# A change to a kernel

A Trainium2 kernel in raw Bass. Each change is traced through the code before it is run; then its result is given, and at the end why.

## The inputs

From the reference program:

~~~python
kernel_name = 'mk_decoder_preln_d2_seqx_r4_6f22cf'
~~~

The reference program's inputs, by name, type and shape:

~~~text
x: float32 [2, 512, 512]
ctx_2048: float32 [2, 1024, 512]
L0_attn_W_in: float32 [2048, 512]
L0_attn_conv_w: float32 [1024, 1024]
L0_attn_W_x: float32 [160, 1024]
L0_attn_W_dt: float32 [1024, 128]
L0_attn_b_dt: float32 [1024]
L0_attn_D: float32 [1024]
L0_attn_W_out: float32 [512, 1024]
L0_xattn_wq: float32 [512, 512]
L0_xattn_bq: float32 [512]
L0_xattn_wkv: float32 [1024, 512]
L0_xattn_bkv: float32 [1024]
L0_xattn_wp: float32 [512, 512]
L0_xattn_bp: float32 [512]
L0_ffn_sw1: float32 [256, 512]
L0_ffn_swg: float32 [256, 512]
L0_ffn_sw2: float32 [512, 256]
L0_ffn_rw1: float32 [16, 256, 128]
L0_ffn_rwg: float32 [16, 256, 128]
L0_ffn_rw2: float32 [16, 128, 256]
L0_ffn_Wg: float32 [16, 512]
L0_ffn_Wdown: float32 [128, 512]
L0_ffn_Wup: float32 [512, 128]
L0_ffn_biases: float32 [16]
L1_attn_qkv_w: float32 [6144, 512]
L1_attn_out_w: float32 [512, 2048]
L1_attn_gate_w: float32 [2048, 512]
L1_attn_norm_w: float32 [2048]
L1_xattn_Wq: float32 [512, 512]
L1_xattn_Wg: float32 [512, 512]
L1_xattn_bg: float32 [512]
L1_xattn_Wkv: float32 [1024, 512]
L1_xattn_Wo: float32 [512, 512]
L1_ffn_gate_w: float32 [2048, 512]
L1_ffn_up_w: float32 [2048, 512]
L1_ffn_down_w: float32 [512, 2048]
~~~

## The kernel

This version passes the check below. Parts that the changes do not touch are left out, as marked.

~~~python
import numpy as np
import concourse.bass as bass
from concourse import mybir
# ... lines 4 to 9 stand in the diff
P = 128
TOK, DM = 1024, 512
TT, KD = TOK // P, DM // P
BANK = 512
CTX = 2048
class Core:
    def __init__(self, nc, dram, out):
        self.nc, self.dram, self.out = nc, dram, out
        self.base = -(-nc.sbuf_base // 64) * 64
        self.x = self.at("x", [P, TT, DM], F32, 0)
        self.xF = self.at("xF", [P, KD, TOK], F32, 16)
        self.xn = self.at("xn", [P, TT, DM], F32, 32)
        self.ident = self.at("ident", [P, P], F32, 48)
        self.identb = self.at("identb", [P, P], BF16, 48.5)
# ... lines 24 to 29 left out
        self.ps = nc.alloc_psum_tensor("ps", [P, 8, BANK], F32)
    def at(self, name, shape, dt, kb):
        off = self.base + int(kb * 1024)
        return self.nc.alloc_sbuf_tensor_at(name, shape, dt, offset=off)
    def sem(self, name):
        s = self.nc.alloc_semaphore(name)
        self.stage_sems.append(s)
        return s
def tiled(ap):
    return ap.rearrange("(k p) n -> p k n", p=P)
def load_constants(c):
# ... lines 41 to 43 left out
    with nc.Block() as block:
        @block.sync
        def _(sp):
            sp.dma_start(c.x[:], tiled(c.dram["x"])).then_inc(loaded, 16)
            sp.dma_start(c.ident[:], c.dram["c_ident"]).then_inc(loaded, 16)
            sp.wait_ge(loaded, 32)
        @block.gpsimd
        def _(pool):
            nc.gpsimd.memset(c.neg_half[:], -0.5)
        @block.vector
        def _(dve):
            dve.wait_ge(loaded, 32)
            nc.vector.tensor_copy(c.identb[:], c.ident[:]).then_inc(identb_ready, 1)
            dve.wait_ge(identb_ready, 1)
# ... lines 58 to 60 left out
def layernorm_dve(c, tag, aggr_done, rstd_done, normed):
# ... lines 62 to 69 left out
    nc.vector.tensor_scalar(c.var_eps[:], c.mv[:, :, 1], 1e-5, None, ALU.add).then_inc(aggr_done, 1)
    dve.wait_ge(rstd_done, 1)
    for t in range(TT):
        nc.vector.tensor_scalar(c.xn[:, t, :], c.x[:, t, :], c.mv[:, t, 0:1], c.rstd[:, t:t + 1],
                                ALU.subtract, ALU.mult).then_inc(normed, 1)
def norm_and_transpose(c, tag, extra_pe=None, extra_act=None):
    nc = c.nc
    normed, turned = c.sem(f"{tag}_normed"), c.sem(f"{tag}_turned")
    moved_act, moved_dve = c.sem(f"{tag}_moved_act"), c.sem(f"{tag}_moved_dve")
    aggr_done, rstd_done = c.sem(f"{tag}_aggr_done"), c.sem(f"{tag}_rstd_done")
    with nc.Block() as block:
        @block.gpsimd
        def _(pool):
            rstd_pool(c, aggr_done, rstd_done)
        @block.vector
        def _(dve):
            layernorm_dve(c, tag, aggr_done, rstd_done, normed)
            for t in range(1, TT, 2):
                dve.wait_ge(turned, t + 1)
                nc.vector.tensor_copy(c.xF[:, :, t * P:(t + 1) * P],
                                      c.ps[:, t, :].rearrange("p (k t) -> p k t", k=KD)).then_inc(moved_dve, 1)
            dve.wait_ge(moved_dve, TT // 2)
        @block.scalar
        def _(act):
            for t in range(0, TT, 2):
                act.wait_ge(turned, t + 1)
                nc.scalar.activation(c.xF[:, :, t * P:(t + 1) * P],
                                     c.ps[:, t, :].rearrange("p (k t) -> p k t", k=KD), ACT.Copy).then_inc(moved_act, 1)
            act.wait_ge(moved_act, TT // 2)
        @block.tensor
        def _(pe):
            for t in range(TT):
                pe.wait_ge(normed, t + 1)
                for k in range(KD):
                    last = nc.tensor.transpose(c.ps[:, t, k * P:(k + 1) * P], c.xn[:, t, k * P:(k + 1) * P], c.ident[:])
                last.then_inc(turned, 1)
def turn_normed(c, tag):
    nc = c.nc
    turned = c.sem(f"{tag}_turned")
    moved_act, moved_dve = c.sem(f"{tag}_moved_act"), c.sem(f"{tag}_moved_dve")
    with nc.Block() as block:
        @block.vector
        def _(dve):
            for t in range(1, TT, 2):
                dve.wait_ge(turned, t + 1)
                nc.vector.tensor_copy(c.xF[:, :, t * P:(t + 1) * P],
                                      c.ps[:, t, :].rearrange("p (k t) -> p k t", k=KD)).then_inc(moved_dve, 1)
        @block.scalar
        def _(act):
            for t in range(0, TT, 2):
                act.wait_ge(turned, t + 1)
                nc.scalar.activation(c.xF[:, :, t * P:(t + 1) * P],
                                     c.ps[:, t, :].rearrange("p (k t) -> p k t", k=KD), ACT.Copy).then_inc(moved_act, 1)
        @block.tensor
        def _(pe):
            for t in range(TT):
                for k in range(KD):
                    last = nc.tensor.transpose(c.ps[:, t, k * P:(k + 1) * P], c.xn[:, t, k * P:(k + 1) * P], c.ident[:])
                last.then_inc(turned, 1)
def mixer(c):
    nc = c.nc
    INTER = 1024
# ... lines 132 to 135 left out
    wpT = c.at("a_wpT", [P, KD, INTER], F32, 116)
    woutT = c.at("a_woutT", [P, KI, DM], F32, 132)
    g = c.at("a_g", [P, KI, TOK], F32, 148)
# ... lines 139 to 142 left out
    with nc.Block() as block:
        @block.sync
        def _(sp):
            sp.dma_start(winx[:], tiled(c.dram["winx"])).then_inc(in_x, 16)
            for h in range(2):
                sp.dma_start(convT[:, :, h * BANK:(h + 1) * BANK],
                             tiled(c.dram["convT"])[:, :, h * BANK:(h + 1) * BANK]).then_inc(in_conv[h], 16)
            sp.dma_start(winzT[:], tiled(c.dram["winzT"])).then_inc(in_rest, 16)
            sp.dma_start(woutT[:], tiled(c.dram["woutT"])).then_inc(in_rest, 16)
            sp.dma_start(Dv[:], c.dram["Dv"]).then_inc(in_rest, 16)
    fused, fused_moved = c.sem("a_fused"), c.sem("a_fused_moved")
    with nc.Block() as block:
        @block.tensor
        def _(pe):
            pe.wait_ge(in_x, 16)
            for n in range(2):
                pe.wait_ge(in_conv[n], 16)
                for m in range(KD):
                    for k in range(KI):
                        last = nc.tensor.matmul(c.ps[:, n * KD + m, :], winx[:, k, m * P:(m + 1) * P],
                                                convT[:, k, n * BANK:(n + 1) * BANK], start=k == 0, stop=k == KI - 1)
                    last.then_inc(fused, 1)
        @block.scalar
        def _(act):
            for j in range(2 * KD):
                n, m = j // KD, j % KD
                act.wait_ge(fused, j + 1)
                nc.scalar.activation(wpT[:, m, n * BANK:(n + 1) * BANK], c.ps[:, j, :], ACT.Copy).then_inc(fused_moved, 1)
            act.wait_ge(fused_moved, 2 * KD)
# ... lines 172 to 175 left out
    with nc.Block() as block:
        @block.tensor
        def _(pe):
            pe.wait_ge(in_rest, 48)
            for j, (n, m) in enumerate(JOBS):
                tok = slice(n * BANK, (n + 1) * BANK)
                if j >= 2:
                    pe.wait_ge(silu_done, j - 1)
                for k in range(KD):
                    last = nc.tensor.matmul(c.ps[:, j % 2, :], winzT[:, k, m * P:(m + 1) * P], c.xF[:, k, tok],
# ... lines 186 to 189 left out
                for k in range(KD):
                    last = nc.tensor.matmul(c.ps[:, 2 + j % 2, :], wpT[:, k, m * P:(m + 1) * P], c.xF[:, k, tok],
# ... lines 192 to 202 left out
        def _(act):
            for j, (n, m) in enumerate(JOBS):
                act.wait_ge(z_done, j + 1)
                if j >= 2:
                    act.wait_ge(g_done, j - 1)
                nc.scalar.activation(sz[:, j % 2, :], c.ps[:, j % 2, :], ACT.Silu).then_inc(silu_done, 1)
        @block.vector
        def _(dve):
            for j, (n, m) in enumerate(JOBS):
                dve.wait_ge(y_done, j + 1)
                dve.wait_ge(silu_done, j + 1)
                nc.vector.scalar_tensor_tensor(g[:, m, n * BANK:(n + 1) * BANK], c.ps[:, 2 + j % 2, :], Dv[:, m:m + 1],
                                               sz[:, j % 2, :], ALU.mult, ALU.mult).then_inc(g_done, 1)
            for t in range(TT):
                dve.wait_ge(out_done, t + 1)
                nc.vector.tensor_tensor(c.x[:, t, :], c.ps[:, 4 + t % 4, :], c.x[:, t, :], ALU.add).then_inc(added, 1)
            dve.wait_ge(added, TT)
ROUND = 1.5 * 2.0 ** 23
def int8_rows(c, tag, src, ints, scale, n, start=None):
    nc, dve = c.nc, c.nc.vector
    step = c.sem(f"{tag}_step")
    inv = c.at(f"{tag}_inv", [P, n], F32, 50.5)
    nc.vector.tensor_reduce(scale[:], src[:], AX.X, ALU.max, apply_absolute_value=True).then_inc(step, 1)
    dve.wait_ge(step, 1)
    nc.vector.tensor_scalar(scale[:], scale[:], 1.0 / 127.0, 1e-8, ALU.mult, ALU.max).then_inc(step, 1)
    dve.wait_ge(step, 2)
    nc.vector.reciprocal(inv[:], scale[:]).then_inc(step, 1)
    dve.wait_ge(step, 3)
    for j in range(n):
        nc.vector.tensor_scalar(src[:, j, :], src[:, j, :], inv[:, j:j + 1], ROUND, ALU.mult, ALU.add).then_inc(step, 1)
    for j in range(n):
        dve.wait_ge(step, 4 + j)
        last = nc.vector.tensor_scalar(ints[:, j, :], src[:, j, :], -ROUND, None, ALU.add)
    return last
def cross_attention(c):
# ... lines 238 to 275 stand in the diff
    with nc.Block() as block:
        @block.sync
        def _(sp):
            sp.dma_start(wkT[:], tiled(c.dram["b_wkT"])).then_inc(in_k, 16)
            for n in range(4):
                sp.dma_start(ctxT[:, :, n * BANK:(n + 1) * BANK],
                             tiled(c.dram["ctxT"])[:, :, n * BANK:(n + 1) * BANK]).then_inc(in_ctx[n], 16)
            sp.dma_start(wvT[:], tiled(c.dram["b_wvT"])).then_inc(in_v, 16)
            sp.dma_start(wq[:], tiled(c.dram["b_wq"])).then_inc(in_wq, 16)
            sp.dma_start(wp[:], tiled(c.dram["b_wp"])).then_inc(in_wq, 16)
            sp.dma_start(bq[:], c.dram["b_bq"]).then_inc(in_b, 16)
            sp.dma_start(bk[:], c.dram["b_bk"]).then_inc(in_b, 16)
            sp.dma_start(bv[:], c.dram["b_bv"].partition_broadcast(P)).then_inc(in_b, 16)
            sp.dma_start(bp[:], c.dram["b_bp"].partition_broadcast(P)).then_inc(in_b, 16)
    k_done, k_moved, v_done, v_moved = (c.sem(f"b_{n}") for n in ("k_done", "k_moved", "v_done", "v_moved"))
    normed, aggr_done, rstd_done = c.sem("b_normed"), c.sem("b_aggr_done"), c.sem("b_rstd_done")
    with nc.Block() as block:
        @block.tensor
        def _(pe):
            pe.wait_ge(in_k, 16)
            for n in range(4):
                pe.wait_ge(in_ctx[n], 16)
                for m in range(KD):
# ... lines 299 to 301 left out
                    for k in range(KD):
                        last = nc.tensor.matmul(c.ps[:, j % 4, :], wkT[:, k, m * P:(m + 1) * P],
                                                ctxT[:, k, n * BANK:(n + 1) * BANK], start=k == 0, stop=k == KD - 1)
                    last.then_inc(k_done, 1)
            pe.wait_ge(in_v, 16)
            for j in range(CTX // P):
                if j >= 4:
                    pe.wait_ge(v_moved, j - 3)
                for k in range(KD):
                    last = nc.tensor.matmul(c.ps[:, 4 + j % 4, :], ctxT[:, k, j * P:(j + 1) * P], wvT[:, k, :],
                                            start=k == 0, stop=k == KD - 1)
                last.then_inc(v_done, 1)
        @block.scalar
        def _(act):
            act.wait_ge(in_b, 64)
            for j in range(4 * KD):
                n, m = j // KD, j % KD
                act.wait_ge(k_done, j + 1)
                nc.scalar.activation(KF[:, m, n * BANK:(n + 1) * BANK], c.ps[:, j % 4, :], ACT.Identity,
# ... lines 321 to 326 stand in the diff
            layernorm_dve(c, "b", aggr_done, rstd_done, normed)
            dve.wait_ge(normed, TT)
            int8_rows(c, "b_x8", c.xn, xq, sx, TT)
            dve.wait_ge(in_wq, 32)
            int8_rows(c, "b_wq8", wq, wq_int, swq, KD)
            int8_rows(c, "b_wp8", wp, wp_int, swp, KD)
            dve.wait_ge(in_b, 64)
            for t in range(TT):
# ... lines 335 to 341 stand in the diff
               + [(xq, xqF, t) for t in range(TT)])
    def turn_target(j):
        _, dst, m = SOURCES[j]
        return dst[:, :, m * P:(m + 1) * P]
    def turned_bank(j):
        return c.ps[:, j % 4, 0:BANK // 2].bitcast(BF16).rearrange("p (k t) -> p k t", k=KD)
    with nc.Block() as block:
        @block.tensor
        def _(pe):
            for j, (src, _, m) in enumerate(SOURCES):
                if j >= 4 and j % 2 == 0:
                    pe.wait_ge(turned_act, (j - 4) // 2 + 1)
                elif j >= 4:
# ... lines 355 to 357 left out
                last.then_inc(turned, 1)
            for t in range(TT):
                last = nc.tensor.matmul(c.ps[:, 4 + t // 4, t % 4 * P:(t % 4 + 1) * P],
                                        sx[:, t:t + 1].to_broadcast([P, P]), c.ident[:], start=True, stop=True)
            last.then_inc(spread, 1)
            for m in range(KD):
                last = nc.tensor.matmul(c.ps[:, 6, m * P:(m + 1) * P],
                                        swp[:, m:m + 1].to_broadcast([P, P]), c.ident[:], start=True, stop=True)
            last.then_inc(spread, 1)
        @block.scalar
        def _(act):
            for j in range(0, len(SOURCES), 2):
                act.wait_ge(turned, j + 1)
                nc.scalar.activation(turn_target(j), turned_bank(j), ACT.Copy).then_inc(turned_act, 1)
            act.wait_ge(spread, 1)
            nc.scalar.activation(sx_row[:].rearrange("p (a n) -> p a n", a=2), c.ps[:, 4:6, :], ACT.Copy)
            act.wait_ge(spread, 2)
            nc.scalar.activation(swp_row[:], c.ps[:, 6, :], ACT.Copy).then_inc(spread_moved, 1)
        @block.vector
        def _(dve):
            for j in range(1, len(SOURCES), 2):
                dve.wait_ge(turned, j + 1)
                nc.vector.tensor_copy(turn_target(j), turned_bank(j)).then_inc(turned_dve, 1)
    q_done, q_scaled, q_ready = c.sem("b_q_done"), c.sem("b_q_scaled"), c.sem("b_q_ready")
    with nc.Block() as block:
        @block.tensor
        def _(pe):
            for j in range(2 * KD):
                n, m = j // KD, j % KD
                for k in range(KD):
                    last = nc.tensor.matmul(c.ps[:, j, :], wqT[:, k, m * P:(m + 1) * P],
                                            xqF[:, k, n * BANK:(n + 1) * BANK], start=k == 0, stop=k == KD - 1)
                last.then_inc(q_done, 1)
        @block.vector
        def _(dve):
            for j in range(2 * KD):
                n, m = j // KD, j % KD
                dve.wait_ge(q_done, j + 1)
                if j >= 2:
                    dve.wait_ge(q_ready, j - 1)
                nc.vector.scalar_tensor_tensor(q_raw[:, j % 2, :], c.ps[:, j, :], swq[:, m:m + 1],
                                               sx_row[:, n * BANK:(n + 1) * BANK], ALU.mult, ALU.mult).then_inc(q_scaled, 1)
        @block.gpsimd
        def _(pool):
            for j in range(2 * KD):
                n, m = j // KD, j % KD
# ... lines 404 to 503 stand in the diff
        @block.tensor
        def _(pe):
            for t in range(TT + 1):
                if t < TT:
                    if t >= 4:
                        pe.wait_ge(oturned_moved, t - 3)
                    for k in range(KD):
                        last = nc.tensor.transpose(obank(t)[:, k, :], oq[:, t, k * P:(k + 1) * P], c.identb[:])
                    last.then_inc(oturned, 1)
                if t >= 1:
                    t0 = t - 1
                    pe.wait_ge(oturned_moved, t0 + 1)
                    if t0 >= 4:
                        pe.wait_ge(out_scaled, t0 - 3)
                    for k in range(KD):
                        last = nc.tensor.matmul(c.ps[:, 4 + t0 % 4, :], oqF[:, k, t0 * P:(t0 + 1) * P], wpT[:, k, :],
# ... lines 520 to 522 left out
        def _(act):
            for t in range(TT):
                act.wait_ge(oturned, t + 1)
                nc.scalar.activation(oqF[:, :, t * P:(t + 1) * P], obank(t), ACT.Copy).then_inc(oturned_moved, 1)
        @block.vector
        def _(dve):
            for t in range(TT):
                dve.wait_ge(out_done, t + 1)
                if t >= 2:
                    dve.wait_ge(added, t - 1)
                nc.vector.scalar_tensor_tensor(tmp[:, t % 2, :], c.ps[:, 4 + t % 4, :], so[:, t:t + 1], swp_row[:],
                                               ALU.mult, ALU.mult).then_inc(out_scaled, 1)
        @block.gpsimd
        def _(pool):
            for t in range(TT):
                pool.wait_ge(out_scaled, t + 1)
                nc.gpsimd.tensor_tensor(c.x[:, t, :], c.x[:, t, :], tmp[:, t % 2, :], ALU.add).then_inc(added, 1)
def experts(c):
    nc = c.nc
    E, LAT, HID, SCALE = 16, 128, 256, 2.5
# ... lines 543 to 549 left out
    bias = c.at("c_bias", [P, E], F32, 68.5)
# ... lines 551 to 553 left out
    sF = c.at("c_sF", [P, KH, TOK], F32, 120)
    xlF = c.at("c_xlF", [P, TOK], F32, 128)
    acc = c.at("c_acc", [P, TT, LAT], F32, 132)
    accF = c.at("c_accF", [P, TOK], F32, 136)
    hF = c.at("c_hF", [P, 2, KH, TOK], F32, 140)
# ... lines 559 to 567 left out
    with nc.Block() as block:
        @block.sync
        def _(sp):
# ... lines 571 to 576 left out
            sp.dma_start(bias[:], c.dram["c_bias"].partition_broadcast(P)).then_inc(in_s, 16)
# ... lines 578 to 583 left out
    step = c.sem("c_step")
    JOBS = [(n, m) for n in range(2) for m in range(KH)]
    with nc.Block() as block:
        @block.tensor
        def _(pe):
# ... lines 589 to 599 left out
            for j, (n, m) in enumerate(JOBS):
                for bank, wT, freed, done in ((j % 2, sgT, relu_done, sg_done), (2 + j % 2, s1T, sh_done, s1_done)):
# ... lines 602 to 606 left out
                    last.then_inc(done, 1)
        @block.scalar
        def _(act):
            act.wait_ge(logit_done, 1)
            nc.scalar.activation(prob[:].rearrange("p t e -> p (t e)"), c.ps[:, 6, 0:TT * E], ACT.Sigmoid).then_inc(prob_done, 1)
            for n in range(2):
                act.wait_ge(lat_done, n + 1)
                nc.scalar.activation(xlF[:, n * BANK:(n + 1) * BANK], c.ps[:, 4 + n, :], ACT.Copy).then_inc(lat_moved, 1)
# ... lines 615 to 622 left out
        def _(dve):
            done = [0]
            def chained(ins):
                done[0] += 1
                ins.then_inc(step, 1)
                dve.wait_ge(step, done[0])
# ... lines 629 to 642 left out
            for j, (n, m) in enumerate(JOBS):
                dve.wait_ge(sq_done, j + 1)
                dve.wait_ge(s1_done, j + 1)
                nc.vector.tensor_tensor(sF[:, m, n * BANK:(n + 1) * BANK], c.ps[:, 2 + j % 2, :], sq[:, j % 2, :],
                                        ALU.mult).then_inc(sh_done, 1)
# ... lines 648 to 651 left out
    with nc.Block() as block:
        @block.tensor
        def _(pe):
            pe.wait_ge(in_r1, 32)
            pe.wait_ge(in_r2, 16)
            def up(e):
                for i in range(PER):
                    j = e * PER + i
                    _, n, m = UP[j]
                    for bank, wT, freed, done in ((j % 2, rgT, r_done, g_done), (2 + j % 2, r1T, h_done, a_done)):
                        if j >= 2:
                            pe.wait_ge(freed, j - 1)
                        nc.tensor.matmul(c.ps[:, bank, :], wT[:, e, m * P:(m + 1) * P], xlF[:, n * BANK:(n + 1) * BANK],
                                         start=True, stop=True).then_inc(done, 1)
# ... lines 666 to 682 left out
        def _(act):
            for j, (e, n, m) in enumerate(UP):
                act.wait_ge(g_done, j + 1)
                nc.scalar.activation(relu[:, j % 2, :], c.ps[:, j % 2, :], ACT.Relu).then_inc(r_done, 1)
                act.wait_ge(r_done, j + 1)
                if j >= 2:
                    act.wait_ge(h_done, j - 1)
                nc.scalar.activation(sq[:, j % 2, :], relu[:, j % 2, :], ACT.Square).then_inc(q_done, 1)
        @block.vector
        def _(dve):
            def hidden(e):
                if e >= 2:
                    dve.wait_ge(y_done, 2 * (e - 1))
                for i in range(PER):
# ... lines 697 to 700 left out
                    nc.vector.tensor_tensor(hF[:, e % 2, m, n * BANK:(n + 1) * BANK], c.ps[:, 2 + j % 2, :], sq[:, j % 2, :],
                                            ALU.mult).then_inc(h_done, 1)
# ... lines 703 to 720 left out
    with nc.Block() as block:
# ... lines 722 to 737 left out
        def _(act):
            for n in range(2):
                act.wait_ge(a_turned, n + 1)
                nc.scalar.activation(accF[:, n * BANK:(n + 1) * BANK], c.ps[:, n, :], ACT.Copy).then_inc(a_moved, 1)
        @block.vector
        def _(dve):
            for t in range(TT):
                dve.wait_ge(out_done, t + 1)
                nc.vector.tensor_tensor(c.x[:, t, :], c.ps[:, 4 + t % 4, :], c.x[:, t, :], ALU.add).then_inc(added, 1)
def linear_attention(c):
    nc = c.nc
    H, D = 32, 64
    PAIRS, GP = H // 2, 4
    G, CH = PAIRS // GP, TT // 2
    F = H * D
    at = 52.0
# ... lines 754 to 760 left out
    wq = take("wq", [P, 2, KD, P], F32, 4)
# ... lines 762 to 765 left out
    qF = take("qF", [P, 2, TOK], F32, 8)
# ... lines 767 to 783 left out
    normed, turned = c.sem("d_ln_n"), None
    a_done, a_moved = c.sem("d_a_done"), c.sem("d_a_moved")
    proj_done, proj_moved = c.sem("d_proj_done"), c.sem("d_proj_moved")
    t_done, t_moved = c.sem("d_t_done"), c.sem("d_t_moved")
# ... lines 788 to 790 left out
    step, zeroed = c.sem("d_step"), c.sem("d_zeroed")
# ... lines 792 to 797 left out
        def _(sp):
            sp.dma_start(kdec[:], c.dram["d_kdec"]).then_inc(in_c, 16)
            sp.dma_start(bdec[:], c.dram["d_bdec"]).then_inc(in_c, 16)
            sp.dma_start(nw[:], c.dram["d_nw"]).then_inc(in_c, 16)
    norm_and_transpose(c, "d_ln")
    with nc.Block() as block:
# ... lines 804 to 820 left out
        def _(pe):
# ... lines 822 to 844 left out
            def products(p):
                pe.wait_ge(proj_moved, first_job(p) + 4)
                for i in range(4):
                    b, hh = i // 2, i % 2
                    j, rows = a_jobs(p) + i, slice(hh * D, (hh + 1) * D)
                    if j >= 2:
                        pe.wait_ge(a_moved, j - 1)
                    for ch in range(CH):
                        tok = slice((b * CH + ch) * P, (b * CH + ch + 1) * P)
# ... lines 854 to 856 left out
            def turn_keys(p):
                for b in range(2):
# ... lines 859 to 863 left out
                    last.then_inc(t_done, 1)
            def updates(p):
                pe.wait_ge(t_moved, 2 * (p + 1))
# ... lines 867 to 918 left out
        def _(act):
            def pair(p):
                j = first_job(p)
                for i in range(6):
                    act.wait_ge(proj_done, j + i + 1)
                    tok = slice(i % 2 * BANK, (i % 2 + 1) * BANK)
# ... lines 925 to 928 left out
                    if i == 2 and p >= 2:
                        act.wait_ge(t_done, 2 * (p - 1))
# ... lines 931 to 935 left out
                    else:
                        nc.scalar.activation(ga[:, p % (2 * GP), tok], src, ACT.Sigmoid).then_inc(proj_moved, 1)
# ... lines 938 to 959 left out
        def _(pool):
            nc.gpsimd.memset(sqsum[:], 0.0).then_inc(zeroed, 1)
            pool.wait_ge(zeroed, 1)
            for p in range(PAIRS):
# ... lines 964 to 968 left out
                for n in range(2):
                    pool.wait_ge(proj_moved, first_job(p) + n + 1)
                    tok = slice(n * BANK, (n + 1) * BANK)
                    nc.gpsimd.tensor_tensor(qD[:, p % 2, tok].rearrange("p (c i) -> p c i", i=P),
                                            qF[:, p % 2, tok].rearrange("p (c i) -> p c i", i=P),
                                            qdec[:, g % 2, p % GP, :].unsqueeze(1).to_broadcast([P, CH, P]),
                                            ALU.mult).then_inc(qd_done, 1)
                for b in range(2):
# ... lines 977 to 979 left out
                    tok = slice(b * BANK, (b + 1) * BANK)
                    nc.gpsimd.tensor_tensor(sqsum[:, tok], sqsum[:, tok], sq[:, b, :], ALU.add).then_inc(sqsum_done, 1)
        @block.vector
        def _(dve):
# ... lines 984 to 988 left out
            def mask_products(p):
# ... lines 990 to 992 left out
                for i in range(4):
# ... lines 994 to 998 left out
                    nc.vector.tensor_tensor(A[:, b, hh, :, :], c.ps[:, 2 + j % 2, :].rearrange("p (c i) -> p c i", i=P),
                                            mask[:, g % 2, h, :].unsqueeze(1).to_broadcast([P, CH, P]),
                                            ALU.mult).then_inc(a_moved, 1)
            def decay_keys(p):
                if p >= 2:
                    dve.wait_ge(u_done, p - 1)
                for b in range(2):
                    dve.wait_ge(t_done, 2 * p + b + 1)
                    nc.vector.tensor_tensor(kT[:, p % 2, b * CH:(b + 1) * CH, :].rearrange("p c (h d) -> p c h d", h=2),
                                            c.ps[:, 4 + b, :].rearrange("p (c h d) -> p c h d", c=CH, h=2),
                                            kdec[:, 2 * p:2 * p + 2].unsqueeze(1).unsqueeze(3).to_broadcast([P, CH, 2, D]),
                                            ALU.mult).then_inc(t_moved, 1)
            def states(p):
# ... lines 1012 to 1014 left out
                for ch in range(CH - 1):
                    for hh in range(2):
                        rows, cols = slice(hh * D, (hh + 1) * D), slice(hh * D, (hh + 1) * D)
# ... lines 1018 to 1029 left out
            def gate(p):
                for b in range(2):
                    tok = slice(b * BANK, (b + 1) * BANK)
                    dve.wait_ge(sq_done, 2 * p + b + 1)
                    nc.vector.scalar_tensor_tensor(ga[:, p % (2 * GP), tok], c.ps[:, 6 + b, :], nw[:, p:p + 1],
                                                   ga[:, p % (2 * GP), tok], ALU.mult, ALU.mult).then_inc(ga_done, 1)
            def add_outputs(g):
                for t in range(TT):
# ... lines 1038 to 1041 left out
                    else:
                        nc.vector.tensor_tensor(y[:, t, :], c.ps[:, 2 + j % 2, :], y[:, t, :], ALU.add).then_inc(a_moved, 1)
# ... lines 1044 to 1051 left out
    with nc.Block() as block:
        @block.tensor
        def _(pe):
            for t in range(TT):
                last = nc.tensor.matmul(c.ps[:, 0, t:t + 1], sqsum[:, t * P:(t + 1) * P], ones[:], start=True, stop=True)
            last.then_inc(sum_done, 1)
        @block.vector
        def _(dve):
            dve.wait_ge(sum_done, 1)
            nc.vector.tensor_scalar(c.var_eps[:], c.ps[:, 0, 0:TT], 1.0 / F, 1e-5, ALU.mult, ALU.add).then_inc(ms_done, 1)
            dve.wait_ge(rs_done, 1)
            for t in range(TT):
                nc.vector.scalar_tensor_tensor(c.x[:, t, :], y[:, t, :], ms[:, t:t + 1], c.x[:, t, :], ALU.mult, ALU.add)
        @block.gpsimd
        def _(pool):
            pool.wait_ge(ms_done, 1)
            nc.gpsimd.tensor_tensor(ms[:], c.var_eps[:], c.neg_half[:], ALU.pow).then_inc(rs_done, 1)
def gated_cross_attention(c):
    nc = c.nc
    H, DH, KEYS = 16, 32, 1024
    ST = CTX // P
    W = P + 1
    ctxT = c.at("e_ctxT", [P, KD, CTX], F32, 52)
    qF = c.at("e_qF", [P, KD, TOK], F32, 52)
# ... lines 1076 to 1078 left out
    wkT = c.at("e_wkT", [P, KD, DM], F32, 149)
    wvT = c.at("e_wvT", [P, KD, DM], F32, 157)
    wqT = c.at("e_wqT", [P, KD, DM], F32, 165)
# ... lines 1082 to 1094 left out
    with nc.Block() as block:
        @block.sync
        def _(sp):
            sp.dma_start(wkT[:], tiled(c.dram["e_wkT"])).then_inc(in_k, 16)
            for n in range(4):
                sp.dma_start(ctxT[:, :, n * BANK:(n + 1) * BANK],
                             tiled(c.dram["ctxT"])[:, :, n * BANK:(n + 1) * BANK]).then_inc(in_ctx[n], 16)
# ... lines 1102 to 1109 left out
    v_done, v_ready, ones_set = c.sem("e_v_done"), c.sem("e_v_ready"), c.sem("e_ones_set")
# ... lines 1111 to 1138 left out
        def _(pool):
            nc.gpsimd.memset(v[:, :, :, P:W], 1.0)
            rstd_pool(c, aggr_done, rstd_done)
        @block.vector
        def _(dve):
            layernorm_dve(c, "e", aggr_done, rstd_done, normed)
            for j in range(ST):
                dve.wait_ge(k_exp, j + 1)
                nc.vector.scalar_tensor_tensor(kf[:, j, :], c.ps[:, j % 4, :], 0.0, ex[:, j % 2, :],
                                               ALU.max, ALU.add).then_inc(k_ready, 1)
# ... lines 1149 to 1153 left out
    with nc.Block() as block:
        @block.sync
        def _(sp):
            sp.dma_start(headsT[:], c.dram["e_headsT"]).then_inc(in_h, 16)
            sp.wait_ge(in_h, 16)
# ... lines 1159 to 1184 left out
        def _(act):
# ... lines 1186 to 1193 left out
            for j, (n, m) in enumerate(JOBS):
                act.wait_ge(g_done, j + 1)
                nc.scalar.activation(gF[:, m, n * BANK:(n + 1) * BANK], c.ps[:, 6 + j % 2, :], ACT.Sigmoid,
                                     bias=bg[:, m:m + 1]).then_inc(g_ready, 1)
# ... lines 1198 to 1214 left out
    with nc.Block() as block:
# ... lines 1216 to 1239 left out
        def _(dve):
# ... lines 1241 to 1245 left out
            for j, (b, m) in enumerate(JOBS):
                tok = slice(b * BANK, (b + 1) * BANK)
# ... lines 1248 to 1265 left out
    chained(nc.vector.tensor_reduce(scale, blocks, AX.X, ALU.max, apply_absolute_value=True))
# ... lines 1267 to 1274 left out
def mx_feed_forward(c):
    nc = c.nc
    INTER = 2048
# ... lines 1278 to 1288 left out
    step = c.sem("f_step")
# ... lines 1290 to 1292 left out
    done = [0]
# ... lines 1294 to 1306 left out
        def _(pool):
            rstd_pool(c, aggr_done, rstd_done)
# ... lines 1309 to 1421 left out
        def _(sp):
            sp.dma_start(tiled(c.out), c.x[:]).then_inc(stored, 16)
            sp.wait_ge(stored, 16)
# ... lines 1425 to 1490 left out
~~~

## The check

Each version is built for the chip and then run in the instruction-level simulator with its race detector on. The run must end, and the outputs must be finite and agree with the reference within bounds. A version can fail by a data race, a semaphore race, a deadlock, NaN or inf, wrong values, a read of memory that it has not written, or a refusal by the build. The simulator fills memory that was never written with NaN and refuses most reads of bytes that still belong to an earlier tile.

## Change 1, to the kernel above

~~~diff
--- before.py
+++ after.py
@@ -4,6 +4,7 @@
 F32 = mybir.dt.float32
 BF16 = mybir.dt.bfloat16
 U32 = mybir.dt.uint32
+F32R = mybir.dt.float32r
 ALU = mybir.AluOpType
 ACT = mybir.ActivationFunctionType
 AX = mybir.AxisListType
@@ -238,38 +239,41 @@
     nc = c.nc
     H, DH, KEYS = 16, 32, 1024
     KT = KEYS // P
-    ctxT = c.at("b_ctxT", [P, KD, CTX], F32, 52)
-    KF = c.at("b_KF", [P, KD, CTX], F32, 84)
-    V = c.at("b_V", [P, CTX // P, DM], F32, 116)
-    wq = c.at("b_wq", [P, KD, DM], F32, 148)
-    wp = c.at("b_wp", [P, KD, DM], F32, 156)
-    qF = c.at("b_qF", [P, KD, TOK], F32, 148)
-    o = c.at("b_o", [P, TT, DM], F32, 164)
-    wkT = c.at("b_wkT", [P, KD, DM], F32, 180)
-    wvT = c.at("b_wvT", [P, KD, DM], F32, 188)
-    wqT = c.at("b_wqT", [P, KD, DM], BF16, 196)
-    wpT = c.at("b_wpT", [P, KD, DM], BF16, 200)
-    bv = c.at("b_bv", [P, DM], F32, 204)
-    wq_int = c.at("b_wq_int", [P, KD, DM], BF16, 164)
-    wp_int = c.at("b_wp_int", [P, KD, DM], BF16, 168)
-    xq = c.at("b_xq", [P, TT, DM], BF16, 172)
-    xqF = c.at("b_xqF", [P, KD, TOK], BF16, 16)
-    sx_row = c.at("b_sx_row", [P, TOK], F32, 24)
-    swp_row = c.at("b_swp_row", [P, DM], F32, 28)
-    q_raw = c.at("b_q_raw", [P, 2, BANK], F32, 52)
-    pr = c.at("b_pr", [P, 2, KEYS], F32, 56)
-    prT = c.at("b_prT", [P, 2, KT, P], F32, 64)
-    oq = c.at("b_oq", [P, TT, DM], BF16, 52)
-    oqF = c.at("b_oqF", [P, KD, TOK], BF16, 60)
+    KF = c.at("b_KF", [P, KD, CTX], F32, 52)
+    V = c.at("b_V", [P, CTX // P, H, DH + 1], F32, 84)
+    wpT = c.at("b_wpT", [P, KD, DM], BF16, 117)
+    bv = c.at("b_bv", [P, DM], F32, 121)
+    swp_row = c.at("b_swp_row", [P, DM], F32, 121)
+    wqT = c.at("b_wqT", [P, KD, DM], BF16, 123)
+    wq_int = c.at("b_wq_int", [P, KD, DM], BF16, 127)
+    wp_int = c.at("b_wp_int", [P, KD, DM], BF16, 131)
+    xq = c.at("b_xq", [P, TT, DM], BF16, 135)
+    wkT = c.at("b_wkT", [P, KD, DM], F32, 143)
+    wvT = c.at("b_wvT", [P, KD, DM], F32, 151)
+    wq = c.at("b_wq", [P, KD, DM], F32, 159)
+    wp = c.at("b_wp", [P, KD, DM], F32, 167)
+    ctxT = c.at("b_ctxT", [P, KD, CTX], F32, 175)
+    xqF = c.at("b_xqF", [P, KD, TOK], BF16, 143)
+    sx_row = c.at("b_sx_row", [P, TOK], F32, 151)
+    q_raw = c.at("b_q_raw", [P, 2, BANK], F32, 155)
+    qF = c.at("b_qF", [P, KD, TOK], F32, 16)
+    o = c.at("b_o", [P, TT, DM], F32, 32)
+    kS = c.at("b_kS", [P, 2, 4, KEYS], F32R, 123)
+    qS = c.at("b_qS", [P, 2, 4, BANK], F32R, 155)
+    k_parts = c.at("b_k_parts", [P, 2, 2, KEYS], F32R, 171)
+    q_parts = c.at("b_q_parts", [P, 2, 2, BANK], F32R, 187)
+    prT = c.at("b_prT", [P, 4, BANK], F32, 195)
+    nm = c.at("b_nm", [P, 2, 16], F32, 203)
+    nm_parts = c.at("b_nm_parts", [16, 2, 2, P], F32R, 203.5)
+    oinv = c.at("b_oinv", [P, 2, 4], F32, 205.5)
+    oq = c.at("b_oq", [P, TT, DM], BF16, 123)
+    oqF = c.at("b_oqF", [P, KD, TOK], BF16, 131)
     bq = c.at("b_bq", [P, KD], F32, 50.0625)
     bk = c.at("b_bk", [P, KD], F32, 50.125)
     sx = c.at("b_sx", [P, TT], F32, 50.1875)
     swq = c.at("b_swq", [P, KD], F32, 50.25)
     swp = c.at("b_swp", [P, KD], F32, 50.3125)
     so = c.at("b_so", [P, TT], F32, 50.375)
-    nmax = c.at("b_nmax", [P, 2], F32, 50.4375)
-    rsum = c.at("b_rsum", [P, 2, H], F32, 50.625)
-    rinv = c.at("b_rinv", [P, 2, H], F32, 50.75)
     bp = c.at("b_bp", [P, DM], F32, 30)
     in_k, in_v, in_wq, in_b = c.sem("b_in_k"), c.sem("b_in_v"), c.sem("b_in_wq"), c.sem("b_in_b")
     in_ctx = [c.sem(f"b_in_ctx{n}") for n in range(4)]
@@ -321,6 +325,7 @@
                                      bias=bk[:, m:m + 1]).then_inc(k_moved, 1)
         @block.gpsimd
         def _(pool):
+            nc.gpsimd.memset(V[:, :, :, DH:DH + 1], 1.0)
             rstd_pool(c, aggr_done, rstd_done)
         @block.vector
         def _(dve):
@@ -335,7 +340,8 @@
                 nc.vector.tensor_tensor(c.x[:, t, :], c.x[:, t, :], bp[:], ALU.add)
             for j in range(CTX // P):
                 dve.wait_ge(v_done, j + 1)
-                nc.vector.tensor_tensor(V[:, j, :], c.ps[:, 4 + j % 4, :], bv[:], ALU.add).then_inc(v_moved, 1)
+                nc.vector.tensor_tensor(V[:, j, :, 0:DH], c.ps[:, 4 + j % 4, :].rearrange("p (h d) -> p h d", h=H),
+                                        bv[:].rearrange("p (h d) -> p h d", h=H), ALU.add).then_inc(v_moved, 1)
     turned, turned_act, turned_dve = c.sem("b_turned"), c.sem("b_turned_act"), c.sem("b_turned_dve")
     spread, spread_moved = c.sem("b_spread"), c.sem("b_spread_moved")
     SOURCES = ([(wq_int, wqT, m) for m in range(KD)] + [(wp_int, wpT, m) for m in range(KD)]
@@ -404,100 +410,166 @@
                 pool.wait_ge(q_scaled, j + 1)
                 nc.gpsimd.tensor_scalar(qF[:, m, n * BANK:(n + 1) * BANK], q_raw[:, j % 2, :], bq[:, m:m + 1],
                                         DH ** -0.5, ALU.add, ALU.mult).then_inc(q_ready, 1)
-    UNITS = [(b, t, h) for b in range(2) for t in range(TT // 2) for h in range(H)]
-    s_done, max_done, exp_done = c.sem("b_s_done"), c.sem("b_max_done"), c.sem("b_exp_done")
-    t_done = [c.sem(f"b_t_done{i}") for i in range(2)]
-    t_moved = [c.sem(f"b_t_moved{i}") for i in range(2)]
-    pv_done, o_ready, inv_done = c.sem("b_pv_done"), c.sem("b_o_ready"), c.sem("b_inv_done")
-    with nc.Block() as block:
-        @block.tensor
-        def _(pe):
-            def scores(u):
-                b, t, h = UNITS[u]
-                rows, tok = slice(h % 4 * DH, (h % 4 + 1) * DH), slice((4 * b + t) * P, (4 * b + t + 1) * P)
-                if u >= 2:
-                    pe.wait_ge(exp_done, u - 1)
+    GROUPS = [(b, f) for b in range(2) for f in range(KD)]
+    NG, QT = len(GROUPS), BANK // P
+    STEPS, UNITS = 4 * KT, 4 * QT
+    UNIT_AT = [i for i in range(STEPS) if i % 4 != 3][:UNITS]
+    TURN_AT = 3 * KT - 1
+    in_st = [[c.sem(f"b_in_st{i}{h}") for h in range(4)] for i in range(2)]
+    in_rows = [c.sem(f"b_in_rows{i}") for i in range(2)]
+    split_done, s_done, max_done = c.sem("b_split_done"), c.sem("b_s_done"), c.sem("b_max_done")
+    nm_turned, nm_split = c.sem("b_nm_turned"), c.sem("b_nm_split")
+    st_done, exp_done, av_done = c.sem("b_st_done"), c.sem("b_exp_done"), c.sem("b_av_done")
+    inv_done, o_ready = c.sem("b_inv_done"), c.sem("b_o_ready")
+    with nc.Block() as block:
+        @block.gpsimd
+        def _(pool):
+            nc.gpsimd.memset(kS[96:98, :, :, :].bitcast(F32), 1.0).then_inc(split_done, 1)
+            done = 1
+            for g, (b, f) in enumerate(GROUPS):
+                s_ = g % 2
+                if g >= 2:
+                    for h in range(4):
+                        pool.wait_ge(in_st[s_][h], 96 * (g // 2))
+                k, q = KF[:, f, b * KEYS:(b + 1) * KEYS], qF[:, f, b * BANK:(b + 1) * BANK]
+                nc.gpsimd.tensor_copy(k_parts[:, s_, 0, :], k).then_inc(split_done, 1)
+                nc.gpsimd.tensor_copy(q_parts[:, s_, 0, :], q).then_inc(split_done, 1)
+                pool.wait_ge(split_done, done + 2)
+                nc.gpsimd.tensor_tensor(k_parts[:, s_, 1, :], k, k_parts[:, s_, 0, :].bitcast(F32), ALU.subtract).then_inc(split_done, 1)
+                nc.gpsimd.tensor_tensor(q_parts[:, s_, 1, :], q, q_parts[:, s_, 0, :].bitcast(F32), ALU.subtract).then_inc(split_done, 1)
+                done += 4
+        @block.sync
+        def _(sp):
+            def stack(g, h):
+                s_, rows = g % 2, slice(h * DH, (h + 1) * DH)
+                sp.wait_ge(split_done, 1 + 4 * (g + 1))
+                if g >= 2:
+                    sp.wait_ge(st_done, STEPS * (g - 2) + KT * (h + 1))
+                for place, part in enumerate((0, 0, 1)):
+                    sp.dma_start(kS[place * DH:(place + 1) * DH, s_, h, :].bitcast(F32),
+                                 k_parts[rows, s_, part, :].bitcast(F32)).then_inc(in_st[s_][h], 16)
+                for place, part in enumerate((0, 1, 0)):
+                    sp.dma_start(qS[place * DH:(place + 1) * DH, s_, h, :].bitcast(F32),
+                                 q_parts[rows, s_, part, :].bitcast(F32)).then_inc(in_st[s_][h], 16)
+            def maxima(g):
+                s_ = g % 2
+                sp.wait_ge(nm_split, 2 * (g + 1))
+                for part in range(2):
+                    for h in range(4):
+                        sp.dma_start(qS[96 + part:97 + part, s_, h, :].bitcast(F32).rearrange("o (t q) -> o t q", q=P),
+                                     nm_parts[h * QT:(h + 1) * QT, s_, part, :].bitcast(F32).unsqueeze(0)).then_inc(in_rows[s_], 16)
+            for h in range(4):
+                stack(0, h)
+            for g in range(NG):
+                for h in range(3):
+                    if g + 1 < NG:
+                        stack(g + 1, h)
+                maxima(g)
+                if g + 1 < NG:
+                    stack(g + 1, 3)
+        @block.tensor
+        def _(pe):
+            def unit(g, u):
+                h, t, s_, n_ = u // QT, u % QT, g % 2, UNITS * g + u
+                if t == 0:
+                    pe.wait_ge(in_st[s_][h], 96 * (g // 2 + 1))
+                if n_ >= 2:
+                    pe.wait_ge(max_done, n_ - 1)
                 for n in range(2):
-                    keys = slice(b * KEYS + n * BANK, b * KEYS + (n + 1) * BANK)
-                    last = nc.tensor.matmul(c.ps[:, 2 * (u % 2) + n, :], qF[rows, h // 4, tok], KF[rows, h // 4, keys],
-                                            start=True, stop=True)
+                    last = nc.tensor.matmul(c.ps[:, 2 * (n_ % 2) + n, :], qS[0:96, s_, h, t * P:(t + 1) * P],
+                                            kS[0:96, s_, h, n * BANK:(n + 1) * BANK], start=True, stop=True)
                 last.then_inc(s_done, 1)
-            def turn(u):
-                pe.wait_ge(exp_done, u + 1)
-                for half in range(2):
-                    if u >= 1:
-                        pe.wait_ge(t_moved[half], u)
-                    for i in range(4):
-                        last = nc.tensor.transpose(c.ps[:, 4 + half, i * P:(i + 1) * P],
-                                                   pr[:, u % 2, (4 * half + i) * P:(4 * half + i + 1) * P], c.ident[:])
-                    last.then_inc(t_done[half], 1)
-            def weigh(u):
-                b, t, h = UNITS[u]
-                group = u // H
-                for half in range(2):
-                    pe.wait_ge(t_moved[half], u + 1)
-                if h == 0 and group >= 2:
-                    pe.wait_ge(o_ready, group - 1)
-                for k in range(KT):
-                    last = nc.tensor.matmul(c.ps[:, 6 + group % 2, h * DH:(h + 1) * DH], prT[:, u % 2, k, :],
-                                            V[:, b * KT + k, h * DH:(h + 1) * DH], start=k == 0, stop=k == KT - 1)
-                last.then_inc(pv_done, 1)
-            n = len(UNITS)
-            scores(0)
-            for u in range(n + 1):
-                if u + 1 < n:
-                    scores(u + 1)
-                if u >= 1:
-                    weigh(u - 1)
-                if u < n:
-                    turn(u)
+            def turn_maxima(g):
+                pe.wait_ge(max_done, UNITS * (g + 1))
+                if g >= 1:
+                    pe.wait_ge(o_ready, 4 * (g - 1) + 2)
+                nc.tensor.transpose(c.ps[0:16, 7, 256:256 + P], nm[:, g % 2, :], c.ident[:]).then_inc(nm_turned, 1)
+            def scores(g, i):
+                h, k, s_, n_ = i // KT, i % KT, g % 2, STEPS * g + i
+                if i == 0:
+                    pe.wait_ge(in_rows[s_], 128 * (g // 2 + 1))
+                if n_ >= 2:
+                    pe.wait_ge(exp_done, n_ - 1)
+                nc.tensor.matmul(c.ps[:, 4 + n_ % 2, :], kS[0:98, s_, h, k * P:(k + 1) * P], qS[0:98, s_, h, :],
+                                 start=True, stop=True).then_inc(st_done, 1)
+            def weigh(g, i):
+                b, f = GROUPS[g]
+                h, k, n_ = i // KT, i % KT, STEPS * g + i
+                pe.wait_ge(exp_done, n_ + 1)
+                if k == 0 and 4 * g + h >= 2:
+                    pe.wait_ge(o_ready, 4 * g + h - 1)
+                if i == 3 * KT and g + 1 < NG:
+                    pe.wait_ge(nm_split, 2 * (g + 2))
+                for t in range(QT):
+                    last = nc.tensor.matmul(c.ps[:, 6 + h % 2, t * (DH + 1):(t + 1) * (DH + 1)], prT[:, n_ % 4, t * P:(t + 1) * P],
+                                            V[:, b * KT + k, 4 * f + h, :], start=k == 0 and t == 0,
+                                            stop=k == KT - 1, skip_group_check=True)
+                last.then_inc(av_done, 1)
+            for u in range(UNITS):
+                unit(0, u)
+            turn_maxima(0)
+            for g in range(NG):
+                for i in range(STEPS):
+                    if i == 0:
+                        scores(g, 0)
+                    if i + 1 < STEPS:
+                        scores(g, i + 1)
+                    if g + 1 < NG and i in UNIT_AT:
+                        unit(g + 1, UNIT_AT.index(i))
+                    weigh(g, i)
+                    if g + 1 < NG and i == TURN_AT:
+                        turn_maxima(g + 1)
         @block.scalar
         def _(act):
-            for u, (b, t, h) in enumerate(UNITS):
-                act.wait_ge(max_done, u + 1)
-                if u >= 2:
-                    act.wait_ge(t_done[1], u - 1)
-                if u >= 2 * H and h == 0:
-                    act.wait_ge(inv_done, u // H - 1)
-                nc.scalar.activation(pr[:, u % 2, :].rearrange("p (a n) -> p a n", a=2),
-                                     c.ps[:, 2 * (u % 2):2 * (u % 2) + 2, :], ACT.Exp, bias=nmax[:, u % 2:u % 2 + 1],
-                                     accum_out=rsum[:, u // H % 2, h:h + 1]).then_inc(exp_done, 1)
-                act.wait_ge(t_done[0], u + 1)
-                if u >= 2:
-                    act.wait_ge(pv_done, u - 1)
-                nc.scalar.activation(prT[:, u % 2, 0:4, :].rearrange("p a n -> p (a n)"), c.ps[:, 4, :],
-                                     ACT.Copy).then_inc(t_moved[0], 1)
-        @block.vector
-        def _(dve):
-            def row_max(u):
-                dve.wait_ge(s_done, u + 1)
-                if u >= 2:
-                    dve.wait_ge(exp_done, u - 1)
-                nc.vector.tensor_reduce(nmax[:, u % 2:u % 2 + 1], c.ps[:, 2 * (u % 2):2 * (u % 2) + 2, :], AX.XY, ALU.max,
+            for n_ in range(NG * STEPS):
+                act.wait_ge(st_done, n_ + 1)
+                if n_ >= 4:
+                    act.wait_ge(av_done, n_ - 3)
+                nc.scalar.activation(prT[:, n_ % 4, :], c.ps[:, 4 + n_ % 2, :], ACT.Exp).then_inc(exp_done, 1)
+        @block.vector
+        def _(dve):
+            def row_max(g, u):
+                n_ = UNITS * g + u
+                if u == 0 and g >= 2:
+                    dve.wait_ge(nm_turned, g - 1)
+                dve.wait_ge(s_done, n_ + 1)
+                nc.vector.tensor_reduce(nm[:, g % 2, u:u + 1], c.ps[:, 2 * (n_ % 2):2 * (n_ % 2) + 2, :], AX.XY, ALU.max,
                                         negate=True).then_inc(max_done, 1)
-            row_max(0)
-            for u, (b, t, h) in enumerate(UNITS):
-                if u + 1 < len(UNITS):
-                    row_max(u + 1)
-                dve.wait_ge(t_done[1], u + 1)
-                if u >= 2:
-                    dve.wait_ge(pv_done, u - 1)
-                nc.vector.tensor_copy(prT[:, u % 2, 4:8, :].rearrange("p a n -> p (a n)"), c.ps[:, 5, :]).then_inc(t_moved[1], 1)
-                if h == H - 1:
-                    group = u // H
-                    dve.wait_ge(exp_done, u + 1)
-                    nc.vector.reciprocal(rinv[:, group % 2, :], rsum[:, group % 2, :]).then_inc(inv_done, 1)
-                    dve.wait_ge(inv_done, group + 1)
-                    dve.wait_ge(pv_done, u + 1)
-                    nc.vector.tensor_tensor(o[:, 4 * b + t, :].rearrange("p (h d) -> p h d", h=H),
-                                            c.ps[:, 6 + group % 2, :].rearrange("p (h d) -> p h d", h=H),
-                                            rinv[:, group % 2, :].unsqueeze(2).to_broadcast([P, H, DH]),
-                                            ALU.mult).then_inc(o_ready, 1)
-            dve.wait_ge(o_ready, TT)
+            def split_maxima(g):
+                s_, turned = g % 2, c.ps[0:16, 7, 256:256 + P]
+                dve.wait_ge(nm_turned, g + 1)
+                if g >= 2:
+                    dve.wait_ge(in_rows[s_], 128 * (g // 2))
+                nc.vector.tensor_copy(nm_parts[:, s_, 0, :], turned).then_inc(nm_split, 1)
+                dve.wait_ge(nm_split, 2 * g + 1)
+                nc.vector.tensor_tensor(nm_parts[:, s_, 1, :], turned, nm_parts[:, s_, 0, :].bitcast(F32),
+                                        ALU.subtract).then_inc(nm_split, 1)
+            def normalise(g, h):
+                b, f = GROUPS[g]
+                n_ = 4 * g + h
+                acc = c.ps[:, 6 + h % 2, 0:QT * (DH + 1)].rearrange("p (t d) -> p t d", t=QT)
+                dve.wait_ge(av_done, STEPS * g + KT * (h + 1))
+                nc.vector.reciprocal(oinv[:, n_ % 2, :], acc[:, :, DH]).then_inc(inv_done, 1)
+                dve.wait_ge(inv_done, n_ + 1)
+                nc.vector.tensor_tensor(o[:, QT * b:QT * (b + 1), (4 * f + h) * DH:(4 * f + h + 1) * DH], acc[:, :, 0:DH],
+                                        oinv[:, n_ % 2, :].unsqueeze(2).to_broadcast([P, QT, DH]), ALU.mult).then_inc(o_ready, 1)
+            for u in range(UNITS):
+                row_max(0, u)
+            split_maxima(0)
+            for g in range(NG):
+                for i in range(STEPS):
+                    if g + 1 < NG and i in UNIT_AT:
+                        row_max(g + 1, UNIT_AT.index(i))
+                    if g + 1 < NG and i == TURN_AT:
+                        split_maxima(g + 1)
+                    if i % KT == 0 and i > 0:
+                        normalise(g, i // KT - 1)
+                normalise(g, 3)
+            dve.wait_ge(o_ready, 4 * NG)
             int8_rows(c, "b_o8", o, oq, so, TT)
     oturned, oturned_moved, out_done, out_scaled = (c.sem(f"b_{n}") for n in ("oturned", "oturned_moved", "out_done", "out_scaled"))
     added = c.sem("b_added")
-    tmp = c.at("b_tmp", [P, 2, DM], F32, 76)
+    tmp = c.at("b_tmp", [P, 2, DM], F32, 139)
     with nc.Block() as block:
         def obank(t):
             return c.ps[:, t % 4, 0:BANK // 2].bitcast(BF16).rearrange("p (k t) -> p k t", k=KD)
~~~

### Trace

**Step 1. Hunks.**
- Header: adds `F32R`.
- Layout: `b_*` buffers are moved. V gains a 33rd column per head. `kS`, `qS`, `k_parts`, `q_parts`, `nm`, `nm_parts` and `oinv` are new; `pr`, `nmax`, `rsum` and `rinv` go.
- Pool: `memset(V[:, :, :, DH:DH + 1], 1.0)` before `rstd_pool`.
- DVE: V is written per head, 32 of 33 columns.
- Attention block: 8 groups of 32 steps and 16 units. PSUM banks 0-3 hold maxima scores, 4-5 transposed scores, 6-7 outputs, and 7 at columns 256:384 the turned maxima. Twenty semaphores.
- `b_tmp` moves to 139.

**Step 2. Space and lifetimes while loading.** KF is 52-84. V is 16·16·33·4 = 33792 B, 84-117. wpT is 117-121, bv 121-123, wqT 123-127, wq_int 127-131, wp_int 131-135, xq 135-143, wkT 143-151, wvT 151-159, wq 159-167, wp 167-175, ctxT 175-207. The top is 207·1024 = 211968 B plus `c.base`; usable space is about 208 KiB = 212992 B, leaving 1024 B for the base. `nc.sbuf_base` is not printed. The old layout ended at 206, so growth is 1 KiB. No overrun can be shown.

**Step 3. Lifetimes later.** xqF 143-151 covers wkT, sx_row and q_raw 151-159 cover wvT, and swp_row covers bv; each is written one block after the last read. qF 16-32 covers bp at 30, whose last read is `c.x[:, t, :] + bp` two blocks earlier. In attention kS is 32 KiB, 123-155; qS 155-171; k_parts 171-187; q_parts 187-195; prT 195-203; nm 203; nm_parts 203.5-205.5; oinv 205.5. All earlier tenants there are dead, and wpT and swp_row at 117-123 survive. `o` at 32-48 replaces xn, consumed by `b_x8`. oq 123-131 overlaps kS; it is written after `dve.wait_ge(o_ready, 4 * NG)`, which follows every `av_done`, hence every score. oqF 131-139 and tmp 139-143 are clear.

**Step 4. V.** Pool writes column 32 and DVE columns 0-31, so bytes are disjoint. PE reads V only in a later block. Every column has a writer.

**Step 5. Pool splitting.** The memset gives `split_done` 1; g=0 copies bring 3, matched by `wait_ge(split_done, done + 2)` = 3; the subtractions bring 5. SP waits 1 + 4 = 5. For g=1 the pool waits 7 and SP 9; for g=7, 31 and 33. Could g=2 overwrite k_parts still being sent? The pool first waits `in_st[0][h]` ≥ 96 for all four heads, six DMAs of 16 each. Reading across cores is not involved, since each subtraction reads its own partitions.

**Step 6. Stacking.** k places are (hi, hi, lo) and q places (hi, lo, hi), so 96 rows give hi·hi + hi·lo + lo·hi. Rows 96-97 of kS are 1.0, and qS rows 96-97 hold the negative maximum in two parts; 98 contraction rows yield score minus maximum. All 98 rows have writers. Both DMA ends are bitcast to F32, so SP is not asked for a cast. stack(2,0) waits `st_done` ≥ 8, stack(2,3) ≥ 32, stack(7,3) ≥ 160 + 32 = 192: group g−2's last reads of that head. Its units ran earlier still.

**Step 7. Shared DMA counts.** Could stack(g+2,h) help meet the wait for stack(g,h)? It needs split g+2, and the pool reaches that only after `in_st` for g is full. `in_rows` gains 8·16 = 128 per group; maxima(g+2) needs `nm_split` for g+2, which DVE gives after waiting for the full earlier count. No mixed totals.

**Step 8. Source of the maxima rows.** `nm_parts[h * QT:(h + 1) * QT, s_, part, :]...unsqueeze(0)` has shape [1, 4, 128]: partitions stand in the second dimension behind one of size 1. The Trainium skill's DMA page says an SBUF-side pattern whose non-leading dimension steps partitions is mis-addressed on the chip. Does it fall here? The leading dimension is size 1 and can be dropped, leaving dim 0 as the partition walk on the source; the destination is one partition with 4·128 elements, legal. Whether the builder drops it is not printed. This stays open as a risk, without a line proving failure. Row order is h·4 + t, matching `u` = h·QT + t.

**Step 9. Units and maxima.** unit n uses banks 2(n%2)+0,1 and waits `max_done` ≥ n−1, so n=2 waits 1. DVE reduces after `s_done` n+1. nm has 16 columns, all written before `max_done` 16(g+1). The g≥2 overwrite waits `nm_turned` ≥ g−1. The transpose [128,16] to [16,128] is fp32 into fp32 PSUM.

**Step 10. Bank 7.** turn_maxima(g+1) at i=23 waits `o_ready` ≥ 4g+2, so head 1 has been read. Head 2 is in bank 6. Head 3 enters bank 7 at i=24 behind `nm_split` ≥ 2(g+2), after DVE's two reads. For g=0, scores(0,0) waits `in_rows`, itself after `nm_split` 2. No collision.

**Step 11. Accumulation.** Only k=0, t=0 starts. The skill's PSUM page states that this clears the whole bank over the written quadrants; t=1..3 at k=0 then overwrite and later k add. Disjoint 33-column slices, 132 in all. Column 32 sums the exponentials.

**Step 12. prT and banks 4-5.** scores n waits `exp_done` ≥ n−1; ACT reuses slot n%4 after `av_done` ≥ n−3; weigh waits `exp_done` ≥ n+1. The last n=255 waits 254, 252 and 256. weigh(g,0) waits `o_ready` ≥ 4g−1, freeing bank 6; h=1 waits 4g, freeing bank 7.

**Step 13. Deadlock.** UNIT_AT is 0,1,2,4,...,18,20, sixteen entries, all before 23. In g=0, units of head 3 start at i=16 and need stack(1,3), issued after maxima(0), already done. At g=1, scores(1,0) needs maxima(1), behind stack(2,2), needing `st_done` 24 of 32. The general case needs 32(g−1)+24 ≤ 32g. DVE at i=8 does row_max then normalise(g,0), whose `av_done` 8 precedes; PE needs that at i=16. At i=23 DVE waits `nm_turned`, whose inputs were produced by i=20 and by normalise(g,1) at i=16. The last group has no units or turn. No cycle.

**Step 14. Normalise.** acc[:, :, 32] gives four sums; `inv_done` n+1 guards the read. Destination tokens 4b..4b+3, head 4f+h match q and V. Each tensor_tensor has only one PSUM input.

**Step 15. Weighing.** No fault is established. The riskiest accesses are the size-1-led maxima DMA, whose handling is unseen, and float32r operands filled through F32 views, where a builder check is possible. Bank 7 sharing is closed by `pe.wait_ge(nm_split, 2 * (g + 2))`. A pass is forecast.

Verdict before the run: it passes the check (chance of passing: 70 in 100).

### Result

The version was refused by the build.

~~~text
ValueError: I-1512: neuron-cc cannot compile the DMA traced at kernel.py:459. Its source access pattern on b_nm_parts_753 is [[1, 1], [512, 4], [1, 128]] ([step, count] in elements, after Bass reshaped it to match the other side), starting at element 0. Dim 0 has a step of 1, but dim 0 on SB visits partitions, which are 512 elements apart in this tensor. To stay inside one partition, make that partition dim 0 with a count of 1 and put the steps in later dims, for example tile[p : p + 1, :].rearrange("o (a b) -> o a b", b=...). To visit several partitions, step a multiple of 512 elements, or issue one DMA for each step of dim 0.
  line 1561, in kernel: r = _run(nc, [arrays], core_ids=[0])
~~~

## Trying a fix

Step 8 raised this form but left it open. The build keeps dim 0, `[1, 1]`, from `unsqueeze(0)` on `nm_parts`, so the partition step 512, count 4, stands second. A repair needs one DMA per partition, because the destination is one partition; `in_rows` then gains 512 per group, not 128.

~~~diff
--- before.py
+++ after.py
@@ -457,6 +457,7 @@
                 for part in range(2):
                     for h in range(4):
-                        sp.dma_start(qS[96 + part:97 + part, s_, h, :].bitcast(F32).rearrange("o (t q) -> o t q", q=P),
-                                     nm_parts[h * QT:(h + 1) * QT, s_, part, :].bitcast(F32).unsqueeze(0)).then_inc(in_rows[s_], 16)
+                        for t in range(QT):
+                            sp.dma_start(qS[96 + part:97 + part, s_, h, t * P:(t + 1) * P].bitcast(F32),
+                                         nm_parts[h * QT + t:h * QT + t + 1, s_, part, :].bitcast(F32)).then_inc(in_rows[s_], 16)
             for h in range(4):
                 stack(0, h)
@@ -488,5 +489,5 @@
                 h, k, s_, n_ = i // KT, i % KT, g % 2, STEPS * g + i
                 if i == 0:
-                    pe.wait_ge(in_rows[s_], 128 * (g // 2 + 1))
+                    pe.wait_ge(in_rows[s_], 512 * (g // 2 + 1))
                 if n_ >= 2:
                     pe.wait_ge(exp_done, n_ - 1)
@@ -540,5 +541,5 @@
                 dve.wait_ge(nm_turned, g + 1)
                 if g >= 2:
-                    dve.wait_ge(in_rows[s_], 128 * (g // 2))
+                    dve.wait_ge(in_rows[s_], 512 * (g // 2))
                 nc.vector.tensor_copy(nm_parts[:, s_, 0, :], turned).then_inc(nm_split, 1)
                 dve.wait_ge(nm_split, 2 * g + 1)
~~~

Each DMA now moves one `[1, 128]` row between single partitions, so no later dim steps partitions. Two parts, four heads and four tiles give 32 DMAs, or 512 per group, and both waits count that. Four groups on each semaphore reach 2048, a larger total than before. The float32r operands and the rest of the new block are still untested behind this refusal, so a second fault could show. A pass is the likelier end. Chance of passing: 72 in 100.

The patched version failed with a data race.

~~~text
RaceCondition: Serialization hazard (Pool instruction with Q7 core 0 writing SBUF partitions 96-111 then Pool instruction with Q7 core 6 writing SBUF partitions 96-111): the earlier instruction is Pool instruction #19 and engine Pool is only synchronized with Pool instructions through #18 when the current instruction issues; two Q7 cores both reading, or both writing, the same 16 SBUF partitions at the same time can corrupt data and hang the Pool engine (seen on trn2 hardware). Make the Pool engine wait for the earlier instruction's completion before it issues the current one.
Earlier instruction:
I-1395 :  PL Memset out=[dt.float32@b_kS_747_set+786432:[[8192, 2], [1, 8192]]] mode=Const constant=1065353216  update:S[b_split_done]++1
Current instruction:
[cut]
~~~

### A second try, on top of the first

The first fault is gone: the build accepts the row DMAs, and a race that the refusal hid now shows. The earlier instruction is Pool #19, the memset of `kS[96:98, :, :, :]`. Its operand starts at partition 96 and the Q7 cores are counted from there, so core 0 writes in partitions 96-111. The current instruction is cut; likely it is the first `tensor_copy` into `k_parts`, which starts at partition 0, so core 6 writes 96-111. Pool is synchronized only through #18, and the first `pool.wait_ge(split_done, done + 2)` stands after both copies. A repair here is a Pool wait on the memset's own increment, count 1, before the loop. The other printed Pool operands of this block start at partition 0, so one wait serves.

~~~diff
--- before.py
+++ after.py
@@ -426,4 +426,5 @@
         def _(pool):
             nc.gpsimd.memset(kS[96:98, :, :, :].bitcast(F32), 1.0).then_inc(split_done, 1)
+            pool.wait_ge(split_done, 1)
             done = 1
             for g, (b, f) in enumerate(GROUPS):
~~~

The memset is complete before any copy issues, so core 0 and core 6 never write partitions 96-111 together. No count changes: `split_done` is 1 at the wait, and every later increment is issued after it, so no uncounted increment races and no cycle arises. What remains is the rest of the attention block, not yet shown to run: the split precision, the shared bank 7 and the waits at 512. Their trace found no fault, so a pass is likely. Chance of passing: 77 in 100.

The patched version passed the check.

The run confirms the row DMAs, the waits at 512 and the Pool wait together, though the patched version was not run on a chip. The patch cures both faults. It gives up only the overlap of the memset with the first copies, and 8 row DMAs per group become 32. The first try's "A repair needs one DMA per partition" is not established: the message also names a dim 0 that steps a multiple of 512.

## Why change 1 failed

The first rule comes from the message: on SBUF, dim 0 walks the partitions, and a count of 1 does not exempt it. The second comes from the race report: two Q7 cores must not both read, or both write, the same 16 partitions at once, and Pool issue order does not prevent it. Before the change the row maxima stayed in `nmax` as a bias, and the attention block had neither SBUF-to-SBUF DMAs nor Pool work.

On a chip. The build refuses this version, so no program exists and nothing reaches a chip.

The trace in hindsight. Step 8 reached the exact line and the right rule, then set it aside with "The leading dimension is size 1 and can be dropped". That clause was false: the message shows the dimension kept as `[1, 1]`. The shape `[16, 2, 2, P]` and the `.unsqueeze(0)` were enough to see the partition step outside dim 0. The Trainium skill's DMA page takes the partition from dim 0 only. Step 8's "without a line proving failure" was therefore false, and step 15 turned an open violation into a forecast of a pass.

The page says that a later dim stepping whole partitions builds and runs but mis-addresses, with only the plain transposed form rejected. Here the build refused the pattern, and the ground that its message names is the step of 1 in dim 0.

Step 5 missed the second fault. It counted the memset's increment but asked only about reads across cores: "Reading across cores is not involved". The slice `kS[96:98, :, :, :]` shows an operand that starts at partition 96, while the copies after it start at 0. Two writes can meet on one group of partitions even where their bytes differ.

Step 3 also has one slip: `q_raw` is first written in the q block, two blocks after the last read of `wvT`, not one, which leaves its conclusion intact.

To carry over. Write each SBUF side of a DMA as [step, count] pairs, and require the partition step in dim 0 and the later dims inside one partition. A leading `unsqueeze(0)` moves it out of dim 0 even though its count is 1. Where Pool compute instructions with no wait between them start at different partitions, work out which Q7 core serves each 16 partitions, and put a wait between them if two cores meet.
